# A change to a kernel

A Trainium2 kernel in raw Bass. Each change is traced through the code before it is run; then its result is given, and at the end why.

## The inputs

From the reference program:

~~~python
kernel_name = 'mk_gnn_resnorm_d2_gnn_r8_3e3e88'
~~~

The reference program's inputs, by name, type and shape:

~~~text
x: float32 [6250, 256]
src: int32 [200000]
dst: int32 [200000]
edge_attr_64: float32 [200000, 64]
edge_weight: float32 [200000]
L0_gnn_W_edge: float32 [64, 64]
L0_gnn_W_n2m: float32 [128, 256]
L0_gnn_Wq: float32 [128, 128]
L0_gnn_bq: float32 [128]
L0_gnn_Wk: float32 [128, 128]
L0_gnn_bk: float32 [128]
L0_gnn_Wv: float32 [128, 128]
L0_gnn_bv: float32 [128]
L0_gnn_We: float32 [128, 64]
L0_gnn_Wskip: float32 [128, 128]
L0_gnn_bskip: float32 [128]
L0_gnn_Wbeta: float32 [1, 384]
L0_gnn_W_m2n: float32 [256, 128]
L1_gnn_wq: float32 [256, 256]
L1_gnn_bq: float32 [256]
L1_gnn_wk: float32 [256, 256]
L1_gnn_bk: float32 [256]
L1_gnn_wv: float32 [256, 256]
L1_gnn_bv: float32 [256]
L1_gnn_ws: float32 [256, 256]
L1_gnn_bs: float32 [256]
L1_gnn_we: float32 [1, 1]
L1_gnn_be: float32 [1]
L1_gnn_g1: float32 [256]
L1_gnn_b1: float32 [256]
L1_gnn_g2: float32 [256]
L1_gnn_b2: float32 [256]
L1_gnn_w_ff1: float32 [256, 512]
L1_gnn_b_ff1: float32 [512]
L1_gnn_w_ff2: float32 [512, 256]
L1_gnn_b_ff2: float32 [256]
~~~

## The kernel

This version passes the check below. Parts that the changes do not touch are left out, as marked.

~~~python
from contextlib import ExitStack
import numpy as np
import concourse.bass as bass
from concourse import mybir
F32, BF16, I32 = mybir.dt.float32, mybir.dt.bfloat16, mybir.dt.int32
ALU = mybir.AluOpType
ACT = mybir.ActivationFunctionType
ENGINE = mybir.EngineType
AX = mybir.AxisListType
P = 128
N, E, D = 6250, 200000, 256
DM, DR, HEADS = 128, 64, 4
OUTC = DM // HEADS
NW = -(-N // P)
NP = NW * P
JT = 4
SUPER = JT * P
NS = -(-E // SUPER)
EP = NS * SUPER
CH = 8
NI = CH * JT
NC = -(-(NS + NW - 1) // CH)
NPAIR = NC * CH
SG = -(-NS // P)
BIG = 1e30
PLACES = 4
ACCS = 4
OHS = 4
LEAD = 5
SUMMED = (((), (), (0,), (1, 2), (3,), (4, 5), (6,), (7,)),
          ((), (), (0,), (1,), (2, 3), (4,), (5, 6), (7,)))
ONE_HOTS = ((), (), (2, 3), (4,), (5, 6), (7,), (), ())
SLOTS = 2 * CH
NO_NODE = 1 << 20
BY_DVE = 2
U = 4
EPS = 1e-5
def after(eng, sem, value):
    if not (isinstance(value, int) and value <= 0):
        eng.wait_ge(sem, value)
def stand_by(eng, gate, sem, value):
    if isinstance(value, int):
        after(eng, sem, value)
    else:
        eng.wait_ge(sem, value)
        eng.sem_inc(gate, 1)
def build(nc, a, out):
    ctx = ExitStack()
    with ctx:
        def sb(name, shape, dt=F32):
            return ctx.enter_context(nc.sbuf_tensor(name, shape, dt))
        def sem(name):
            return ctx.enter_context(nc.semaphore(name))
        def dram(name, shape, dt=F32):
            return nc.dram_tensor(name, shape, dt, kind="Internal").ap()
# ... lines 56 to 59 left out
        x1_d = dram("x1_d", (NP, D))
# ... lines 61 to 87 left out
        w_f1 = sb("w_f1", [P, 2, 2 * D])
        b_f1 = sb("b_f1", [P, 4])
        w_f2 = sb("w_f2", [P, 4, D])
# ... lines 91 to 110 left out
        ps = ctx.enter_context(nc.psum_tensor("ps", [P, 8, 512], F32))
# ... lines 112 to 119 left out
        rows = sb("rows", [P, SLOTS * JT * (D + 1)])
        space = [rows[:, b * CH * JT * (D + 1):(b + 1) * CH * JT * (D + 1)] for b in range(2)]
        kv_rows = rows[:, 0:SLOTS * JT * D].rearrange("p (s j n) -> p s j n", s=SLOTS, j=JT)
        x1_rows = rows[:, :].rearrange("p (s j n) -> p s j n", s=SLOTS, j=JT)
        HB = SUPER // 2
# ... lines 125 to 166 left out
        used = [0] * len(space)
        def slot_buffers(*shape):
            bufs = []
            for b in range(U):
                size, half = int(np.prod(shape)), b % len(space)
                buf = space[half][:, used[half]:used[half] + size]
                used[half] += size
                bufs.append(buf.rearrange("p (k n) -> p k n", n=shape[1]) if len(shape) == 2 else buf)
            return bufs
        def norm_buffers():
            return [slot_buffers(n) for n in (6, 2, 1, 1)]
        nrow, nacc, nsum, nres = slot_buffers(D), slot_buffers(D + 1), slot_buffers(D + 1), slot_buffers(D + 1)
        nT, nT2, nden = slot_buffers(4, P), slot_buffers(4, P), slot_buffers(HEADS)
        shared = list(used)
        nx, nh, nbig, nxr, nlow, nz = (slot_buffers(2, P), slot_buffers(D), slot_buffers(4 * DM), slot_buffers(DM),
                                       slot_buffers(D + 1), slot_buffers(8))
        norm_x1 = norm_buffers()
        nq = [msg_space[:, b * 512:b * 512 + 512].bitcast(BF16)[:, 0:3 * (D + 1)].rearrange("p (k n) -> p k n", k=3) for b in range(U)]
        used[:] = shared
        nskip, natt, nx2, nup, nffn, nagain, nend = [slot_buffers(D) for _ in range(7)]
        norm_att, norm_ffn, norm_end = norm_buffers(), norm_buffers(), norm_buffers()
# ... lines 188 to 198 left out
        phases = [0]
        def end_phase(eng, n):
            eng.drain().then_inc(s_phase, 1)
            eng.wait_ge(s_phase, 5 * n)
        def held(ap, slot):
            return ap[:, bass.ds(slot, 1), :, :].rearrange("p o j n -> p (o j) n")
        def load_row(engine, ap, low=None, top=None, because=None):
            return nc.values_load_multi_w_load_instructions(ap, engines=[engine], min_val=low, max_val=top,
                                                            skip_runtime_bounds_check_because=because)[1]
        def load_slots(engine, c):
            return zip(range(CH * c, CH * c + CH),
                       load_row(engine, slot_tab[0:1, CH * c:CH * c + CH], 0, SLOTS - 1, "the table holds t & 15"))
        def window(ap, w):
            return ap[bass.ds(w, 1)].rearrange("o p c -> (o p) c")
        def node_rows(ap, w):
            return ap[bass.ds(w * P, P), :]
        def slots(name):
            return [sem(f"{name}{b}") for b in range(U)]
        n0 = dict(load=slots("n0_loaded"), store=slots("n0_stored"), m=sem("n0_m"), mT=sem("n0_mT"),
                  big=sem("n0_projected"), kv=sem("n0_biased"))
        loaded = slots("n_loaded")
        n1 = dict(load=loaded, store=slots("n1_stored"), z=sem("n1_gate_sum"), en=sem("n1_gate_exp"),
                  mix=sem("n1_mixed"), tp=sem("n1_mixedT"), tc=sem("n1_mixedT_copied"), y=sem("n1_out"),
                  x1=sem("n1_x1"), xt=sem("n1_x1T"), xc=sem("n1_x1T_copied"),
                  q=sem("n1_qT"), qc=sem("n1_qT_copied"), qk=sem("n1_qk"), high=sem("n1_high"), low=sem("n1_low"), split=sem("n1_split"))
        def turns(b):
            return -(-(NW - b) // U)
        def loaded2(b, k):
            return 48 * (turns(b) + k)
        n2 = dict(load=loaded, store=slots("n2_stored"), mean=sem("n2_attention"), tp=sem("n2_T"),
                  tc=sem("n2_T_copied"), lin=sem("n2_linear"), x2=sem("n2_x2"),
                  xt=sem("n2_x2T"), xc=sem("n2_x2T_copied"), u=sem("n2_up"), g=sem("n2_gelu"), f=sem("n2_ffn"),
                  skip=sem("n2_skip"), up=sem("n2_x2_bias"), end=sem("n2_x1_bias"), res=sem("n2_result"))
        roots1 = [(sem("n1_var"), sem("n1_rstd")) + tuple(norm_x1)]
        roots2 = [(sem(f"n2_var{r}"), sem(f"n2_rstd{r}")) + tuple(bufs) for r, bufs in enumerate((norm_att, norm_ffn, norm_end))]
        def edge_sems(n):
            names = ("oht", "e", "q", "score", "masked", "turned", "pens", "ends", "arranged", "carries", "spreadback",
                     "landed", "full", "fullT", "below", "prob", "shrink_in", "shrink", "so_in", "so", "msg", "msgp", "agg",
                     "acc", "first", "added")
            s = {x: sem(f"l{n}_{x}") for x in names if n == 0 or x not in ("e", "added")}
            for x in ("gathered", "stored"):
                s[x] = [sem(f"l{n}_{x}{b}") for b in range(2)]
            return s
# ... lines 242 to 250 left out
        L0.s, L0.H, L0.D, L0.table, L0.q_d, L0.acc_d, L0.AW = s_l[0], HEADS, DM, kv_d, q0_d, acc0_d, DM + HEADS
        L1.s, L1.H, L1.D, L1.table, L1.q_d, L1.acc_d, L1.AW = s_l[1], 1, D, x1_d, q1_d, acc1_d, D + 1
# ... lines 253 to 255 left out
        L0.rows, L1.rows = kv_rows, x1_rows
# ... lines 257 to 260 left out
        for L in (L0, L1):
            L.R = NI * L.H
        def chunks(eng, emit):
            emit(0, 0, True, False)
            for c in range(1, NC):
                emit(c, c % 2, True, True)
            emit(NC, NC % 2, False, True)
        def loads_done(L, c, st):
            return L.loads_before + 16 * (CH // PLACES * c + st // PLACES + 1)
        def more(c, st):
            return not (isinstance(c, int) and CH * c + st >= NPAIR)
        def pipeline(eng, *items):
            def step(n):
                for item in items:
                    at = []
                    for stage, lag in item if isinstance(item, list) else [item]:
                        if 0 <= n - lag < NW:
                            k, b = divmod(n - lag, U)
                            at.append(stage(n - lag, b, k))
                    while isinstance(item, list) and at:
                        at = [stage for stage in at if next(stage, "ended") != "ended"]
                        eng.drain()
            lags = [lag for item in items for stage, lag in (item if isinstance(item, list) else [item])]
            for n in range(min(0, *lags), NW + max(lags)):
                step(n)
        def q_ps(L, b):
            if L.H == HEADS:
                return ps[:, 2 * b, :]
            return ps[:, 2 * b:2 * b + 2, :].rearrange("p k n -> p (k n)")
        def e_ps(b):
            return ps[:, 2 * b + 1, :]
        def agg_ps(L, b):
            return ps[:, 4 + b, 0:L.AW]
# ... lines 294 to 297 left out
        def _(sp):
            gate = sem("sp_gate")
            def wait(s, value):
                stand_by(sp, gate, s, value)
# ... lines 302 to 316 left out
            def n0_load(w, b, k):
                wait(n0["m"], w - U + 1)
                sp.dma_start(nx[b][:, :, :], a["xT"][:, :, bass.ds(w * P, P)]).then_inc(n0["load"][b], 16)
            def n0_store_q(w, b, k):
                wait(n0["kv"], w + 1)
                sp.dma_start(window(q0_d, w), nbig[b][:, 0:DM]).then_inc(n0["store"][b], 16)
            pipeline(sp, (n0_load, -3), (n0_store_q, 1))
            for b in range(U):
                sp.wait_ge(n0["store"][b], 48 * turns(b))
            sp.wait_ge(s_zst, 32)
            sp.wait_ge(s_tab, 1)
# ... lines 328 to 330 left out
                def free_idx(c):
                    wait(s["masked"], c - 1)
# ... lines 333 to 341 left out
                def keep_idx(c, par):
                    for st in range(CH):
                        wait(s_idx[st], 16 * (c + 1))
                    sp.dma_start(window(idx_d, c), idx[par][:, :, :].rearrange("p s j -> p (s j)")).then_inc(s_kept, 16)
                def load_idx_chunk(c, par):
                    wait(s_idx[0], L.idx_before + 16 * c)
                    sp.dma_start(idx[par][:, :, :].rearrange("p s j -> p (s j)"), window(idx_d, c)).then_inc(s_idx[0], 16)
# ... lines 349 to 363 left out
                def load_ahead(c, par, st):
                    g = CH * c + st
                    wait(s["q"], g - 1)
                    load_pair(g + 2, (par + (st + 2) // CH) % 2, (st + 2) % CH)
                def tell_landed(g):
                    even, odd = landing.pop(g)
                    sp.wait_ge(s["gathered"][0], even)
                    sp.wait_ge(s["gathered"][1], odd)
                    sp.sem_inc(s["landed"], 1)
# ... lines 373 to 403 left out
            def n1_load(w, b, k):
                wait(n1["x1"], w - U + 1)
                sp.dma_start(nacc[b][:, 0:L0.AW], window(acc0_d, sp.value_load(last_int[0:1, bass.ds(w, 1)]))).then_inc(n1["load"][b], 16)
                sp.dma_start(nxr[b][:, :], window(xr_d, w)).then_inc(n1["load"][b], 16)
                sp.dma_start(nrow[b][:, :], node_rows(a["x"], w)).then_inc(n1["load"][b], 16)
            def n1_store_x1(w, b, k):
                wait(n1["x1"], w + 1)
                sp.dma_start(node_rows(x1_d, w), nres[b][:, 0:D]).then_inc(n1["store"][b], 16)
            def n1_store_q(w, b, k):
                wait(n1["split"], w + 1)
                sp.dma_start(window(q1_d, w).rearrange("p (k n) -> p k n", k=3), nq[b][:, :, :])\
                  .then_inc(n1["store"][b], 16)
            pipeline(sp, (n1_load, -1), (n1_store_x1, 3), (n1_store_q, 4))
            for b in range(U):
                sp.wait_ge(n1["store"][b], 32 * turns(b))
            end_phase(sp, 3)
            edge_loads(L1)
            end_phase(sp, 4)
            def n2_load(w, b, k):
                wait(n2["tp"], w - U + 1)
                wait(n2["skip"], w - U + 1)
                wait(n2["load"][b], loaded2(b, k))
                sp.dma_start(nacc[b][:, :], window(acc1_d, sp.value_load(last_int[0:1, bass.ds(w, 1)]))).then_inc(n2["load"][b], 16)
                sp.dma_start(nrow[b][:, :], node_rows(x1_d, w)).then_inc(n2["load"][b], 16)
            def n2_load_again(w, b, k):
                wait(roots2[2][0], w - U + 1)
                wait(n2["load"][b], loaded2(b, k) + 32)
                sp.dma_start(nagain[b][:, :], node_rows(x1_d, w)).then_inc(n2["load"][b], 16)
            def n2_store(w, b, k):
                wait(n2["res"], w + 1)
                sp.dma_start(node_rows(out, w), nres[b][:, 0:D]).then_inc(n2["store"][b], 16)
            pipeline(sp, (n2_load, -2), (n2_load_again, 1), (n2_store, 6))
            for b in range(U):
                sp.wait_ge(n2["store"][b], 16 * turns(b))
        @block.gpsimd
        def _(pool):
            pool.iota(iota_row[:, :], [[1, P]], base=0, channel_multiplier=0, allow_small_or_imprecise_dtypes=True)
            pool.iota(iota_col[:, :], [[0, 1]], base=0, channel_multiplier=1, allow_small_or_imprecise_dtypes=True)
# ... lines 442 to 481 left out
            def gathers(L):
                s = L.s
                summed = s["msg" if L is L0 else "agg"]
                starts = {}
                for t in range(NS):
                    if t % 8 == LEAD - 1:
                        k = t - LEAD + 1
                        starts.update(zip(range(k, k + 8), load_row(ENGINE.Pool, start_tab[0:1, k:k + 8], 0, NPAIR)))
                    if t >= LEAD:
                        stand_by(pool, gate, s["score"], starts[t - LEAD + 1])
                    if t >= SLOTS:
                        stand_by(pool, gate, summed, starts.pop(t - SLOTS + 1))
                    after(pool, s["gathered"][t % 2], 64 * (t // 2))
                    for j in range(JT):
                        pool.indirect_dma_start(
                            out=L.rows[:, t % SLOTS, j, 0:D], out_offset=None, in_=L.table,
                            in_offset=bass.IndirectOffsetOnAxis(ap=src_all[:, t * JT + j:t * JT + j + 1], axis=0))\
                            .then_inc(s["gathered"][t % 2], 16)
            def root(norm):
                var_ready, rstd_ready, _, _, ve, rstd = norm
                def stage(w, b, k):
                    pool.wait_ge(var_ready, w + 1)
                    pool.tensor_tensor(rstd[b][:, :], ve[b][:, :], minus_half[:, :], ALU.pow).then_inc(rstd_ready, 1)
                return stage
            gathers(L0)
            end_phase(pool, 2)
            def n1_split(w, b, k):
                pool.wait_ge(n1["low"], w + 1)
                pool.tensor_copy(nq[b][:, 1, :], nlow[b][:, :])
                pool.drain()
                pool.tensor_tensor(nq[b][:, 2, :], nlow[b][:, :], nq[b][:, 1, :], ALU.subtract).then_inc(n1["split"], 1)
            pipeline(pool, (root(roots1[0]), 2), (n1_split, 4))
            end_phase(pool, 3)
            pool.memset(x1_rows[:, :, :, D], 1.0)
            pool.drain()
            gathers(L1)
            end_phase(pool, 4)
            def n2_skip(w, b, k):
                pool.wait_ge(n2["load"][b], loaded2(b, k) + 32)
                after(pool, roots2[0][0], w - U + 1)
                pool.tensor_tensor(nskip[b][:, :], nrow[b][:, :], rows1[:, BS, :], ALU.add).then_inc(n2["skip"], 1)
            def n2_x2_bias(w, b, k):
                pool.wait_ge(n2["x2"], w + 1)
                after(pool, roots2[1][0], w - U + 1)
                pool.tensor_tensor(nup[b][:, :], nx2[b][:, :], rows1[:, BF2, :], ALU.add).then_inc(n2["up"], 1)
            def n2_x1_bias(w, b, k):
                pool.wait_ge(n2["load"][b], loaded2(b, k + 1))
                pool.tensor_tensor(nagain[b][:, :], nagain[b][:, :], rows1[:, B2, :], ALU.add).then_inc(n2["end"], 1)
            pipeline(pool, (n2_skip, -1), (n2_x1_bias, 4), (n2_x2_bias, 2), (root(roots2[1]), 4), (root(roots2[0]), 1),
                     (root(roots2[2]), 5))
        @block.scalar
        def _(act):
            gate = sem("act_gate")
            def wait(s, value):
                stand_by(act, gate, s, value)
            act.wait_ge(s_iota, 2)
# ... lines 538 to 540 left out
            def n0_messagesT(w, b, k):
                wait(n0["m"], w + 1)
                wait(n0["big"], w - U + 1)
                act.activation(nT[b][:, 0, :], ps[:, 2 * b, 0:P], ACT.Copy).then_inc(n0["mT"], 1)
            def n0_store_kv(w, b, k):
                wait(n0["kv"], w + 1)
                act.dma_start(node_rows(kv_d, w), nres[b][:, 0:2 * DM]).then_inc(n0["store"][b], 16)
                act.dma_start(window(xr_d, w), nxr[b][:, :]).then_inc(n0["store"][b], 16)
            pipeline(act, (n0_messagesT, 0), (n0_store_kv, 1))
            end_phase(act, 1)
            def edge(L):
                s = L.s
                step_of = {}
                def load_row_of(g):
# ... lines 555 to 558 left out
                    if g % CH == 4:
                        wait(s["first"], g // CH + 1)
                    act.dma_start(dst_row[g % PLACES][:, :], a["dst_row"][bass.ds(step_of.pop(g), 1), :].partition_broadcast(P))\
                       .then_inc(s["ld_row"][g % PLACES], 16)
                def spread_nodes(c, st):
                    c, st = c + st // CH, st % CH
                    g = CH * c + st
                    wait(s["ld_row"][st % PLACES], loads_done(L, c, st))
                    wait(s["q"], g - PLACES + 1)
                    act.activation(L.oht[st % PLACES], dst_row[st % PLACES][:, :], ACT.Abs, scale=-1.0,
                                   bias=node_tab[:, bass.ds(g, 1)])
                def spread_nodes_end(c, st):
                    c, st = c + st // CH, st % CH
                    act.activation(L.oht[st % PLACES], L.oht[st % PLACES], ACT.Relu, scale=-1.0, bias=ones[:, 0:1])\
                       .then_inc(s["oht"], 1)
                    load_row_of(CH * c + st + 2)
                def edge_nodes(c, par, st, first=0):
                    for j in range(first, JT):
                        act.activation(oh[:, st % OHS, j, :], iota_row[:, :], ACT.Abs, scale=-1.0,
                                       bias=rel[par][:, st, j:j + 1])
                def weigh_nodes(par, st):
                    for j in range(BY_DVE, JT):
                        n, o = st * JT + j, oh[:, st % OHS, j, :]
                        i = act.activation(o, o, ACT.Relu, scale=prob_neg[par][:, n:n + 1], bias=prob[par][:, n, 0:1])
                    i.then_inc(s["msgp"], 1)
                def edge_nodes_end(first, count):
                    o = oh[:, first % OHS:first % OHS + count, :, :]
                    act.activation(o, o, ACT.Relu, scale=-1.0, bias=ones[:, 0:1])
                def messages(c, par, st):
                    wait(s["agg"], CH * c + st - OHS + 1)
                    act.activation(msg[st % OHS][:, :, :].rearrange("p j (h c) -> p j h c", h=HEADS)[:, :, :, OUTC],
                                   prob[par][:, st * JT:(st + 1) * JT, :], ACT.Copy).then_inc(s["msgp"], 1)
                def store(c, st):
                    g, b = CH * c + st, st % 2
                    after(act, s["acc"], g + 1)
                    after(act, s["stored"][b], 16 * (CH // 2 * c + st // 2))
                    act.dma_start(window(L.acc_d, g), acc[st % ACCS][:, 0:L.AW]).then_inc(s["stored"][b], 16)
# ... lines 596 to 665 left out
            def n1_gate(w, b, k):
                wait(n1["z"], w + 1)
                act.activation(nz[b][:, 3:4], nz[b][:, 0:1], ACT.Exp, scale=-1.0).then_inc(n1["en"], 1)
            def n1_mixedT(w, b, k):
                wait(n1["tp"], w + 1)
                act.activation(nT[b][:, 0, :], ps[:, 2 * b, 0:P], ACT.Copy).then_inc(n1["tc"], 1)
            def n1_x1T(w, b, k):
                wait(n1["xt"], w + 1)
                act.activation(nT[b][:, 2:4, :], ps[:, 2 * b, 0:2 * P].rearrange("p (k n) -> p k n", k=2), ACT.Copy)\
                   .then_inc(n1["xc"], 1)
            def n1_qT(w, b, k):
                wait(n1["q"], w + 1)
                for m in range(2):
                    i = act.activation(nT2[b][:, m, :], ps[:, 2 * b + 1, m * P:(m + 1) * P], ACT.Identity,
                                       bias=b_q1[:, m:m + 1])
                i.then_inc(n1["qc"], 1)
            def n1_high(w, b, k):
                wait(n1["qk"], w + 1)
                act.activation(nq[b][:, 0, :], ps[:, 2 * b, 0:D + 1], ACT.Copy, scale=D ** -0.5).then_inc(n1["high"], 1)
            pipeline(act, (n1_high, 4), (n1_x1T, 3), (n1_qT, 3), (n1_mixedT, 1), (n1_gate, 0))
            end_phase(act, 3)
            edge(L1)
            end_phase(act, 4)
            def n2_T(w, b, k):
                wait(n2["tp"], w + 1)
                act.activation(nT[b][:, :, :], ps[:, 2 * b, :].rearrange("p (k n) -> p k n", k=4), ACT.Copy)\
                   .then_inc(n2["tc"], 1)
            def n2_x2T(w, b, k):
                wait(n2["xt"], w + 1)
                act.activation(nT[b][:, 0:2, :], ps[:, 2 * b, 0:2 * P].rearrange("p (k n) -> p k n", k=2), ACT.Copy)\
                   .then_inc(n2["xc"], 1)
            def n2_gelu(w, b, k):
                wait(n2["u"], w + 1)
                for m in range(4):
                    i = act.activation(nT2[b][:, m, :], ps[:, 2 * b + 1, m * P:(m + 1) * P], ACT.Gelu_apprx_tanh,
                                       bias=b_f1[:, m:m + 1])
                i.then_inc(n2["g"], 1)
            pipeline(act, (n2_T, 0), (n2_gelu, 3), (n2_x2T, 2))
        @block.vector
        def _(v):
            v.wait_ge(s_iota, 1)
            v.tensor_scalar(ident[:, :], iota_row[:, :], iota_col[:, 0:1], None, ALU.is_equal)
            v.tensor_scalar(tri[:, :], iota_row[:, :], iota_col[:, 0:1], None, ALU.is_gt)
            v.memset(ones[:, :], 1.0)
# ... lines 710 to 782 left out
            def n0_bias(w, b, k):
                v.wait_ge(n0["big"], w + 1)
                after(v, n0["store"][b], 48 * k)
                proj = ps[:, 2 * b + 1, :]
                v.scalar_tensor_tensor(nbig[b][:, 0:DM], proj[:, 0:DM], OUTC ** -0.5, b_qkvs[:, 0:DM], ALU.mult, ALU.add)
                v.tensor_tensor(nres[b][:, 0:2 * DM], proj[:, DM:3 * DM], b_qkvs[:, DM:3 * DM], ALU.add)
                v.tensor_tensor(nxr[b][:, :], proj[:, 3 * DM:4 * DM], b_qkvs[:, 3 * DM:4 * DM], ALU.add)\
                 .then_inc(n0["kv"], 1)
            pipeline(v, (n0_bias, 1))
            end_phase(v, 1)
            def edge(L):
                s, H, R = L.s, L.H, L.R
                slot = {}
                def first_node(c, par):
                    v.wait_ge(s["ld_row"][0], loads_done(L, c, 0))
                    v.tensor_tensor(rel_first[par][0:H, :], dst_row[0][0:H, 0:1], base_tab[0:H, bass.ds(CH * c, 1)],
                                    ALU.subtract).then_inc(s["first"], 1)
                def add_edges(c, par, st):
                    b = st % 2
                    kv = held(kv_rows, slot[CH * c + st]).rearrange("p j (m n) -> p j m n", m=2)
                    v.wait_ge(s["landed"], CH * c + st + 1)
                    v.wait_ge(s["e"], CH * c + st + 1)
                    v.tensor_tensor(kv, kv, e_ps(b).rearrange("p (j n) -> p j n", j=JT).unsqueeze(2)
                                    .to_broadcast([P, JT, 2, DM]), ALU.add).then_inc(s["added"], 1)
                def products(c, par, st):
                    v.wait_ge(s["q"], CH * c + st + 1)
                    half = prod[:, :, st % 2 * DM:(st % 2 + 1) * DM]
                    v.tensor_tensor(half, held(kv_rows, slot[CH * c + st])[:, :, 0:DM],
                                    q_ps(L, st % 2).rearrange("p (j n) -> p j n", j=JT), ALU.mult)
                def scores_of(c, par, st):
                    v.tensor_reduce(score[par][:, st * JT:(st + 1) * JT, :],
                                    prod[:, :, st % 2 * DM:(st % 2 + 1) * DM]
                                    .rearrange("p j (h n) -> p j h n", h=HEADS), AX.X, ALU.add)\
                     .then_inc(s["score"], 1)
# ... lines 817 to 899 left out
                def subtract(c, par):
                    v.tensor_scalar(shrink_in[0:H, :], run_f[par][0:H, 0:1], full[0:H, 0:1], 0.0, ALU.subtract, ALU.min)\
                     .then_inc(s["shrink_in"], 1)
                    v.tensor_scalar(first_oh[0:H, :], iota_row[0:H, :], rel_first[par][0:H, 0:1], None, ALU.is_equal)
                    v.wait_ge(s["fullT"], c + 1)
                    v.tensor_tensor(below[:, 0:R], biased[:, :, 0:H].rearrange("p n h -> p (n h)") if H == HEADS else
                                    biased[:, :, 0], turn_ps[:, 2 * P:2 * P + R], ALU.subtract).then_inc(s["below"], 1)
                def shrink_first(c):
                    v.wait_ge(s["shrink"], c + 1)
                    v.scalar_tensor_tensor(shrink_d[0:H, 0:H], ident[0:H, 0:H], shrink[0:H, 0:1], ident[0:H, 0:H],
                                           ALU.mult, ALU.subtract).then_inc(s["so_in"], 1)
# ... lines 911 to 924 left out
                def shrink_sums(c):
                    v.wait_ge(s["so"], c + 1)
                    v.tensor_scalar(rescale[:, 0:H], so_ps[:, 0:H], 1.0, None, ALU.add)
                    v.drain()
                    v.tensor_tensor(acc_scaled[:, 0:L.AW].rearrange("p (h c) -> p h c", h=H),
                                    acc[(CH - 1) % ACCS][:, 0:L.AW].rearrange("p (h c) -> p h c", h=H),
                                    rescale[:, 0:H].unsqueeze(2).to_broadcast([P, H, L.AW // H]), ALU.mult)
                def accumulate(c, st):
                    g, b = CH * c + st, st % 2
                    old = acc_scaled if st == 0 else acc[(st - 1) % ACCS]
                    v.wait_ge(s["agg"], g + 1)
                    after(v, s["stored"][b], 16 * (CH // 2 * c + st // 2 - ACCS // 2 + 1))
                    v.scalar_tensor_tensor(acc[st % ACCS][:, 0:L.AW], old[:, 0:L.AW], keep_tab[:, bass.ds(g, 1)], agg_ps(L, b),
                                           ALU.mult, ALU.add).then_inc(s["acc"], 1)
# ... lines 939 to 951 left out
                    def sum_and_scan_tiles(c, par):
                        if L is L0 and not (isinstance(c, int) and c == 0):
                            accumulate(c - 1, CH - 1)
                        scan_tiles(c, par)
# ... lines 956 to 1001 left out
            def moments(h, b, norm):
                var_ready, _, stats, mv, ve, _ = norm
                yield
                v.bn_stats(stats[b][:, :], h)
                yield
                v.bn_aggr(mv[b][:, :], stats[b][:, :])
                yield
                v.tensor_scalar(ve[b][:, :], mv[b][:, 1:2], EPS, None, ALU.add).then_inc(var_ready, 1)
            def normal(out_, h, w, b, norm):
                _, rstd_ready, _, mv, _, rstd = norm
                v.wait_ge(rstd_ready, w + 1)
                return v.tensor_scalar(out_, h, mv[b][:, 0:1], rstd[b][:, 0:1], ALU.subtract, ALU.mult)
            def heads(ap):
                return ap.rearrange("p (h c) -> p h c", h=HEADS)
# ... lines 1016 to 1018 left out
            def n1_mean(w, b, k):
                v.wait_ge(n1["load"][b], 48 * (k + 1))
                sums = heads(nacc[b][:, 0:L0.AW])
                def gate_sum(m, part, z):
                    return v.tensor_tensor_reduce(out=mixed[b], in0=part, in1=w_gate[:, m, :], scale=1.0, scalar=z,
                                                  op0=ALU.mult, op1=ALU.add, accum_out=nz[b][:, m:m + 1])
# ... lines 1025 to 1034 left out
            def n1_mix(w, b, k):
                v.wait_ge(n1["en"], w + 1)
                v.tensor_scalar(nz[b][:, 4:5], nz[b][:, 3:4], 1.0, None, ALU.add)
                yield
                v.reciprocal(nz[b][:, 5:6], nz[b][:, 4:5])
                yield
                v.scalar_tensor_tensor(mixed[b], more_x[b], nz[b][:, 5:6], mean[b], ALU.mult, ALU.add)\
                 .then_inc(n1["mix"], 1)
            def n1_residual(w, b, k):
                v.wait_ge(n1["y"], w + 1)
                v.tensor_tensor(nh[b][:, :], nrow[b][:, :], ps[:, 2 * b + 1, 0:D], ALU.add)
                yield from moments(nh[b][:, :], b, roots1[0])
            def n1_norm(w, b, k):
                after(v, n1["store"][b], 32 * k)
                normal(nres[b][:, 0:D], nh[b][:, :], w, b, roots1[0]).then_inc(n1["x1"], 1)
                yield
            def n1_low(w, b, k):
                v.wait_ge(n1["high"], w + 1)
                after(v, n1["split"], w - U + 1)
                v.scalar_tensor_tensor(nlow[b][:, :], ps[:, 2 * b, 0:D + 1], D ** -0.5, nq[b][:, 0, :],
                                       ALU.mult, ALU.subtract).then_inc(n1["low"], 1)
                yield
            pipeline(v, [(n1_norm, 3), (n1_mix, 1), (n1_mean, 0), (n1_residual, 2), (n1_low, 4)])
            end_phase(v, 3)
            edge(L1)
            end_phase(v, 4)
            def n2_weights(w, b, k):
                v.wait_ge(n2["load"][b], loaded2(b, k) + 32)
                v.tensor_scalar(nden[b][:, 0:1], nacc[b][:, D:D + 1], 1e-12, None, ALU.max)
                yield
                v.reciprocal(nden[b][:, 1:2], nden[b][:, 0:1])
            def n2_mean(w, b, k):
                v.tensor_scalar(nsum[b][:, :], nacc[b][:, :], nden[b][:, 1:2], None, ALU.mult).then_inc(n2["mean"], 1)
                yield
                v.wait_ge(n2["skip"], w + 1)
                v.scalar_tensor_tensor(nskip[b][:, :], rows1[:, BV, :], nsum[b][:, D:D + 1], nskip[b][:, :],
                                       ALU.mult, ALU.add)
            def n2_attended(w, b, k):
                v.wait_ge(n2["lin"], w + 1)
                v.tensor_tensor(natt[b][:, :], nskip[b][:, :], ps[:, 2 * b + 1, 0:D], ALU.add)
                yield from moments(natt[b][:, :], b, roots2[0])
            def n2_norm1(w, b, k):
                _, rstd_ready, _, mv, _, rstd = roots2[0]
                v.scalar_tensor_tensor(nx2[b][:, :], natt[b][:, :], mv[b][:, 0:1], rows1[:, G1, :], ALU.subtract, ALU.mult)
                yield
                v.wait_ge(rstd_ready, w + 1)
                v.scalar_tensor_tensor(nx2[b][:, :], nx2[b][:, :], rstd[b][:, 0:1], rows1[:, B1, :], ALU.mult, ALU.add)\
                 .then_inc(n2["x2"], 1)
            def n2_forward(w, b, k):
                v.wait_ge(n2["f"], w + 1)
                v.wait_ge(n2["up"], w + 1)
                v.tensor_tensor(nffn[b][:, :], nup[b][:, :], ps[:, 2 * b, 0:D], ALU.add)
                yield from moments(nffn[b][:, :], b, roots2[1])
            def n2_norm2(w, b, k):
                _, rstd_ready, _, mv, _, rstd = roots2[1]
                v.scalar_tensor_tensor(nffn[b][:, :], nffn[b][:, :], mv[b][:, 0:1], rows1[:, G2, :], ALU.subtract, ALU.mult)
                yield
                v.wait_ge(rstd_ready, w + 1)
                v.wait_ge(n2["end"], w + 1)
                v.scalar_tensor_tensor(nend[b][:, :], nffn[b][:, :], rstd[b][:, 0:1], nagain[b][:, :], ALU.mult, ALU.add)
                yield from moments(nend[b][:, :], b, roots2[2])
            def n2_norm3(w, b, k):
                after(v, n2["store"][b], 16 * k)
                normal(nres[b][:, 0:D], nend[b][:, :], w, b, roots2[2]).then_inc(n2["res"], 1)
                yield
            pipeline(v, [(n2_forward, 4), (n2_mean, 0), (n2_norm1, 2), (n2_norm2, 5), (n2_norm3, 6), (n2_weights, -1), (n2_attended, 1)])
        @block.tensor
        def _(pe):
            gate = sem("pe_gate")
            def mm(out_, lhsT, rhs, first=True, last=True):
                return pe.matmul(out_, lhsT=lhsT, rhs=rhs, start=first, stop=last)
            pe.wait_ge(s_cst, 2)
# ... lines 1107 to 1118 left out
            pe.wait_ge(s_w, 16 * N_WEIGHTS)
            mm(ps[:, 7, 0:DM], w_edge[:, :], w_et[:, :]).then_inc(s_wcp, 1)
            pe.wait_ge(s_begun, 2)
            mm(ps[0:1, 3, 0:P], last_pair[:, 0:1], ident[:, :]).then_inc(s_pairs, 1)
            pe.wait_ge(s_tab, 1)
            pe.wait_ge(s_wc, 1)
            def n0_messages(w, b, k):
                pe.wait_ge(n0["load"][b], 16 * (k + 1))
                after(pe, n0["mT"], w - U + 1)
                for m in range(2):
                    i = mm(ps[:, 2 * b, 0:P], w_n2m[:, m, :], nx[b][:, m, :], m == 0, m == 1)
                i.then_inc(n0["m"], 1)
            def n0_project(w, b, k):
                pe.wait_ge(n0["mT"], w + 1)
                after(pe, n0["kv"], w - U + 1)
                mm(ps[:, 2 * b + 1, :], nT[b][:, 0, :], w_qkvs[:, :]).then_inc(n0["big"], 1)
            pipeline(pe, (n0_messages, 0), (n0_project, 1))
            end_phase(pe, 1)
            def edge(L):
# ... lines 1138 to 1148 left out
                def queries_ready(c, st):
                    pe.wait_ge(s["ld_q"][st % PLACES], loads_done(L, c, st))
                    pe.wait_ge(s["oht"], CH * c + st + 1)
# ... lines 1152 to 1163 left out
                def bias_products(par, st):
                    if L is L1:
                        for j in range(JT):
                            n = st * JT + j
                            i = mm(qb_ps[par][:, 3 * n:3 * (n + 1)], L.oht[st % PLACES][:, j * P:(j + 1) * P],
                                   L.qw[st % PLACES][:, D::D + 1])
                        if st != 1:
                            i.then_inc(s["q"], 1)
                def turn(c):
                    stand_by(pe, gate, s["masked"], c + 1)
                    sc = biased[:, :, 0:H].rearrange("p n h -> p (n h)") if H == HEADS else biased[:, :, 0]
                    pn = pen[:, :, 0:H].rearrange("p n h -> p (n h)") if H == HEADS else pen[:, :, 0]
                    pe.transpose(turn_ps[0:R, 0:P], sc, ident[:, :])
                    pe.transpose(turn_ps[0:R, P:2 * P], pn, ident[:, :]).then_inc(s["turned"], 1)
                def arrange(c):
                    stand_by(pe, gate, s["ends"], c + 1)
                    mm(arr_ps[0:H, :], sel_h[H][0:R, :], spread[0:R, :, :].rearrange("p m n -> p (m n)"))\
                        .then_inc(s["arranged"], 1)
                def carry_back(c):
                    stand_by(pe, gate, s["carries"], c + 1)
                    mm(back_ps[0:R, :], sel_ht[H][0:H, 0:R], carry[0:H, :, :].rearrange("p m n -> p (m n)"))\
                        .then_inc(s["spreadback"], 1)
                def turn_back(c):
                    stand_by(pe, gate, s["full"], c + 1)
                    pe.transpose(turn_ps[:, 2 * P:2 * P + R], full[0:R, :], ident[0:R, 0:R]).then_inc(s["fullT"], 1)
                def shrink_first(c):
                    stand_by(pe, gate, s["so_in"], c + 1)
                    mm(so_ps[:, 0:H], first_oh[0:H, :], shrink_d[0:H, 0:H]).then_inc(s["so"], 1)
                def back(c, par, st):
                    g, b = CH * c + st, st % 2
# ... lines 1194 to 1250 left out
            def n1_mixedT(w, b, k):
                pe.wait_ge(n1["mix"], w + 1)
                pe.transpose(ps[:, 2 * b, 0:P], nbig[b][:, DM:2 * DM], ident[:, :]).then_inc(n1["tp"], 1)
            def n1_out(w, b, k):
                pe.wait_ge(n1["tc"], w + 1)
                mm(ps[:, 2 * b + 1, 0:D], nT[b][:, 0, :], w_m2n[:, :]).then_inc(n1["y"], 1)
            def n1_x1T(w, b, k):
                pe.wait_ge(n1["x1"], w + 1)
                for m in range(2):
                    i = pe.transpose(ps[:, 2 * b, m * P:(m + 1) * P], nres[b][:, m * P:(m + 1) * P], ident[:, :])
                i.then_inc(n1["xt"], 1)
            def n1_qT(w, b, k):
                pe.wait_ge(n1["xc"], w + 1)
                for f in range(2):
                    for m in range(2):
                        i = mm(ps[:, 2 * b + 1, f * P:(f + 1) * P], w_q1[:, m, f * P:(f + 1) * P], nT[b][:, 2 + m, :],
                               m == 0, m == 1)
                i.then_inc(n1["q"], 1)
            def n1_qk(w, b, k):
                pe.wait_ge(n1["qc"], w + 1)
                for m in range(2):
                    i = mm(ps[:, 2 * b, 0:D + 1], nT2[b][:, m, :], w_k1t[:, m, :], m == 0, m == 1)
                i.then_inc(n1["qk"], 1)
# ... lines 1274 to 1276 left out
            end_phase(pe, 4)
            def n2_T(w, b, k):
                pe.wait_ge(n2["mean"], w + 1)
                for m in range(4):
                    part = nsum[b] if m < 2 else nrow[b]
                    i = pe.transpose(ps[:, 2 * b, m * P:(m + 1) * P], part[:, m % 2 * P:(m % 2 + 1) * P], ident[:, :])
                i.then_inc(n2["tp"], 1)
            def n2_lin(w, b, k):
                pe.wait_ge(n2["tc"], w + 1)
                for m in range(4):
                    i = mm(ps[:, 2 * b + 1, 0:D], nT[b][:, m, :], (w_v1 if m < 2 else w_s1)[:, m % 2, :], m == 0, m == 3)
                i.then_inc(n2["lin"], 1)
            def n2_x2T(w, b, k):
                pe.wait_ge(n2["x2"], w + 1)
                for m in range(2):
                    i = pe.transpose(ps[:, 2 * b, m * P:(m + 1) * P], nx2[b][:, m * P:(m + 1) * P], ident[:, :])
                i.then_inc(n2["xt"], 1)
            def n2_up(w, b, k):
                pe.wait_ge(n2["xc"], w + 1)
                for f in range(4):
                    for m in range(2):
                        i = mm(ps[:, 2 * b + 1, f * P:(f + 1) * P], w_f1[:, m, f * P:(f + 1) * P], nT[b][:, m, :],
                               m == 0, m == 1)
                i.then_inc(n2["u"], 1)
            def n2_down(w, b, k):
                pe.wait_ge(n2["g"], w + 1)
                for m in range(4):
                    i = mm(ps[:, 2 * b, 0:D], nT2[b][:, m, :], w_f2[:, m, :], m == 0, m == 3)
                i.then_inc(n2["f"], 1)
            pipeline(pe, (n2_T, 0), (n2_up, 3), (n2_lin, 0), (n2_down, 3), (n2_x2T, 2))
N_WEIGHTS = 17
def kernel(x, src, dst, edge_attr_64, edge_weight, **w):
    import concourse.bacc as bacc
    from concourse.bass_utils import run_bass_kernel_spmd
    def arr(v):
        return np.asarray(v)
    def halves(m):
        m = arr(m)
        return m.reshape(-1, P, m.shape[1]).transpose(1, 0, 2)
    x, src, dst = arr(x), arr(src), arr(dst)
    xp = np.zeros((NP, D), x.dtype)
    xp[:N] = x
    def padded(v, fill):
        p = np.full((EP,) + v.shape[1:], fill, v.dtype)
        p[:E] = v
        return p
    def tiles(v):
        return v.reshape(NS, JT, P).transpose(0, 2, 1)
    dstp = padded(dst, NO_NODE)
    before = np.full(EP, -1, dst.dtype)
    before[1:] = dstp[:-1]
    ew = padded(arr(edge_weight), 0).view(np.int32)
    idx = np.concatenate([tiles(v) for v in (dstp, before, ew)], axis=2)
    sched = np.zeros((SG * P, 3), dst.dtype)
    sched[:, 1] = -P
    sched[:, 2] = -1
    lasts = [min(SUPER * (t + 1), E) - 1 for t in range(NS)]
    sched[:NS, 0] = dst[::SUPER]
    sched[:NS, 1] = dst[lasts]
    sched[1:NS, 2] = dst[lasts[:-1]]
    sched = sched.reshape(SG, P, 3).transpose(1, 0, 2)
    k1t = np.concatenate([arr(w["L1_gnn_wk"]).T, arr(w["L1_gnn_bk"])[:, None]], axis=1)
    arrays = {
        "xT": xp.T.reshape(2, P, NP).transpose(1, 0, 2), "x": xp, "idx": idx, "src": tiles(padded(src, 0)).transpose(1, 0, 2).reshape(P, NS * JT), "dst_row": dstp.reshape(NS, SUPER),
        "ea2": np.concatenate([padded(arr(edge_attr_64), 0).reshape(NS, 2, 2, P, DR).transpose(0, 2, 4, 1, 3).reshape(NS, P, 2 * P),
                               np.zeros((1, P, 2 * P), np.float32)]),
        "sched": sched,
        "w_n2m": halves(arr(w["L0_gnn_W_n2m"]).T),
        "w_qkvs": np.concatenate([arr(w["L0_gnn_" + n]).T for n in ("Wq", "Wk", "Wv", "Wskip")], axis=1),
        "b_qkvs": np.concatenate([arr(w["L0_gnn_" + n]) for n in ("bq", "bk", "bv", "bskip")])[None],
        "w_edge": np.concatenate([arr(w["L0_gnn_W_edge"])] * 2, axis=1), "w_et": arr(w["L0_gnn_We"]).T, "w_beta": arr(w["L0_gnn_Wbeta"]),
        "w_m2n": arr(w["L0_gnn_W_m2n"]).T, "w_q1": halves(w["L1_gnn_wq"]),
        "b_q1": arr(w["L1_gnn_bq"]).reshape(2, P).T, "w_k1t": halves(k1t), "w_v1": halves(w["L1_gnn_wv"]),
        "w_s1": halves(w["L1_gnn_ws"]), "w_f1": halves(w["L1_gnn_w_ff1"]), "b_f1": arr(w["L1_gnn_b_ff1"]).reshape(4, P).T,
        "w_f2": halves(w["L1_gnn_w_ff2"]),
        "rows1": np.concatenate([arr(w["L1_gnn_" + n]) for n in ("bv", "bs", "g1", "b1", "g2", "b2", "b_ff2")])[None],
        "we_be": np.concatenate([arr(w["L1_gnn_we"]).reshape(-1), arr(w["L1_gnn_be"])])[None],
    }
    arrays = {n: np.ascontiguousarray(v) for n, v in arrays.items()}
    nc = bacc.Bacc("TRN2", target_bir_lowering=False, num_devices=1, dynamic_dma_scratch_size=32768)
    aps = {n: nc.dram_tensor("in_" + n, v.shape, mybir.dt.from_np(v.dtype), kind="ExternalInput").ap()
           for n, v in arrays.items()}
    out = nc.dram_tensor("out", (NP, D), F32, kind="ExternalOutput").ap()
    build(nc, aps, out)
    r = run_bass_kernel_spmd(nc, [{"in_" + n: v for n, v in arrays.items()}], core_ids=[0])
    return r.results[0]["out"][:N]
~~~

## The check

Each version is built for the chip and then run in the instruction-level simulator with its race detector on. The run must end, and the outputs must be finite and agree with the reference within bounds. A version can fail by a data race, a semaphore race, a deadlock, NaN or inf, wrong values, a read of memory that it has not written, or a refusal by the build. The simulator fills memory that was never written with NaN and refuses most reads of bytes that still belong to an earlier tile.

## Change 1, to the kernel above

~~~diff
--- before.py
+++ after.py
@@ -176,7 +176,12 @@
         def norm_buffers():
             return [slot_buffers(n) for n in (6, 2, 1, 1)]
         nrow, nacc, nsum, nres = slot_buffers(D), slot_buffers(D + 1), slot_buffers(D + 1), slot_buffers(D + 1)
+        at_T, at_T2 = used[0], used[0] + U // 2 * 4 * P
         nT, nT2, nden = slot_buffers(4, P), slot_buffers(4, P), slot_buffers(HEADS)
+        def of_pair(at, b, m):
+            both = rows[:, :].rearrange("p (h n) -> p h n", h=len(space))
+            first = at + (b // 2 * 4 + m) * P
+            return both[:, :, first:first + P]
         shared = list(used)
         nx, nh, nbig, nxr, nlow, nz = (slot_buffers(2, P), slot_buffers(D), slot_buffers(4 * DM), slot_buffers(DM),
                                        slot_buffers(D + 1), slot_buffers(8))
@@ -224,10 +229,13 @@
         def turns(b):
             return -(-(NW - b) // U)
         def loaded2(b, k):
-            return 48 * (turns(b) + k)
+            return 48 * turns(b) + 32 * (k + 1)
+        def again2(b, k):
+            return 16 * (turns(b) + k + 1)
         n2 = dict(load=loaded, store=slots("n2_stored"), mean=sem("n2_attention"), tp=sem("n2_T"),
                   tc=sem("n2_T_copied"), lin=sem("n2_linear"), x2=sem("n2_x2"),
                   xt=sem("n2_x2T"), xc=sem("n2_x2T_copied"), u=sem("n2_up"), g=sem("n2_gelu"), f=sem("n2_ffn"),
+                  again=n0["load"], read=n1["z"], centre=n1["en"],
                   skip=sem("n2_skip"), up=sem("n2_x2_bias"), end=sem("n2_x1_bias"), res=sem("n2_result"))
         roots1 = [(sem("n1_var"), sem("n1_rstd")) + tuple(norm_x1)]
         roots2 = [(sem(f"n2_var{r}"), sem(f"n2_rstd{r}")) + tuple(bufs) for r, bufs in enumerate((norm_att, norm_ffn, norm_end))]
@@ -269,20 +277,26 @@
             return L.loads_before + 16 * (CH // PLACES * c + st // PLACES + 1)
         def more(c, st):
             return not (isinstance(c, int) and CH * c + st >= NPAIR)
-        def pipeline(eng, *items):
+        def pipeline(eng, *items, group=1):
             def step(n):
                 for item in items:
                     at = []
                     for stage, lag in item if isinstance(item, list) else [item]:
-                        if 0 <= n - lag < NW:
-                            k, b = divmod(n - lag, U)
-                            at.append(stage(n - lag, b, k))
+                        for w in range(group * (n - lag), group * (n - lag + 1)):
+                            if 0 <= w < NW:
+                                k, b = divmod(w, U)
+                                at.append(stage(w, b, k))
                     while isinstance(item, list) and at:
                         at = [stage for stage in at if next(stage, "ended") != "ended"]
                         eng.drain()
             lags = [lag for item in items for stage, lag in (item if isinstance(item, list) else [item])]
-            for n in range(min(0, *lags), NW + max(lags)):
+            for n in range(min(0, *lags), -(-NW // group) + max(lags)):
                 step(n)
+        def ends_pair(w):
+            return w % 2 == 1 or w == NW - 1
+        def up_ps(w, b, f):
+            bank = 4 * (b // 2) + 1 + 2 * (f // 2)
+            return ps[:, bank, f % 2 * D:f % 2 * D + (w % 2 + 1) * P].rearrange("p (h n) -> p h n", n=P)
         def q_ps(L, b):
             if L.H == HEADS:
                 return ps[:, 2 * b, :]
@@ -422,17 +436,15 @@
             def n2_load(w, b, k):
                 wait(n2["tp"], w - U + 1)
                 wait(n2["skip"], w - U + 1)
-                wait(n2["load"][b], loaded2(b, k))
                 sp.dma_start(nacc[b][:, :], window(acc1_d, sp.value_load(last_int[0:1, bass.ds(w, 1)]))).then_inc(n2["load"][b], 16)
                 sp.dma_start(nrow[b][:, :], node_rows(x1_d, w)).then_inc(n2["load"][b], 16)
             def n2_load_again(w, b, k):
                 wait(roots2[2][0], w - U + 1)
-                wait(n2["load"][b], loaded2(b, k) + 32)
-                sp.dma_start(nagain[b][:, :], node_rows(x1_d, w)).then_inc(n2["load"][b], 16)
+                sp.dma_start(nagain[b][:, :], node_rows(x1_d, w)).then_inc(n2["again"][b], 16)
             def n2_store(w, b, k):
                 wait(n2["res"], w + 1)
                 sp.dma_start(node_rows(out, w), nres[b][:, 0:D]).then_inc(n2["store"][b], 16)
-            pipeline(sp, (n2_load, -2), (n2_load_again, 1), (n2_store, 6))
+            pipeline(sp, (n2_load, -2), (n2_load_again, 1), (n2_store, 4), group=2)
             for b in range(U):
                 sp.wait_ge(n2["store"][b], 16 * turns(b))
         @block.gpsimd
@@ -517,7 +529,7 @@
             gathers(L1)
             end_phase(pool, 4)
             def n2_skip(w, b, k):
-                pool.wait_ge(n2["load"][b], loaded2(b, k) + 32)
+                pool.wait_ge(n2["load"][b], loaded2(b, k))
                 after(pool, roots2[0][0], w - U + 1)
                 pool.tensor_tensor(nskip[b][:, :], nrow[b][:, :], rows1[:, BS, :], ALU.add).then_inc(n2["skip"], 1)
             def n2_x2_bias(w, b, k):
@@ -525,10 +537,10 @@
                 after(pool, roots2[1][0], w - U + 1)
                 pool.tensor_tensor(nup[b][:, :], nx2[b][:, :], rows1[:, BF2, :], ALU.add).then_inc(n2["up"], 1)
             def n2_x1_bias(w, b, k):
-                pool.wait_ge(n2["load"][b], loaded2(b, k + 1))
+                pool.wait_ge(n2["again"][b], again2(b, k))
                 pool.tensor_tensor(nagain[b][:, :], nagain[b][:, :], rows1[:, B2, :], ALU.add).then_inc(n2["end"], 1)
-            pipeline(pool, (n2_skip, -1), (n2_x1_bias, 4), (n2_x2_bias, 2), (root(roots2[1]), 4), (root(roots2[0]), 1),
-                     (root(roots2[2]), 5))
+            pipeline(pool, (n2_x2_bias, 1), (root(roots2[1]), 2), (root(roots2[2]), 3), (n2_x1_bias, 2), (root(roots2[0]), 0),
+                     (n2_skip, -2), group=2)
         @block.scalar
         def _(act):
             gate = sem("act_gate")
@@ -695,12 +707,18 @@
                 act.activation(nT[b][:, 0:2, :], ps[:, 2 * b, 0:2 * P].rearrange("p (k n) -> p k n", k=2), ACT.Copy)\
                    .then_inc(n2["xc"], 1)
             def n2_gelu(w, b, k):
-                wait(n2["u"], w + 1)
-                for m in range(4):
-                    i = act.activation(nT2[b][:, m, :], ps[:, 2 * b + 1, m * P:(m + 1) * P], ACT.Gelu_apprx_tanh,
-                                       bias=b_f1[:, m:m + 1])
-                i.then_inc(n2["g"], 1)
-            pipeline(act, (n2_T, 0), (n2_gelu, 3), (n2_x2T, 2))
+                if not ends_pair(w):
+                    return
+                wait(n2["u"], w // 2 + 1)
+                for f in range(4):
+                    act.activation(of_pair(at_T2, b, f)[:, 0:w % 2 + 1, :], up_ps(w, b, f), ACT.Gelu_apprx_tanh,
+                                   bias=b_f1[:, f:f + 1]).then_inc(n2["g"], 1)
+            def n2_norm3(w, b, k):
+                wait(n2["centre"], NW + w + 1)
+                wait(n2["store"][b], 16 * k)
+                act.activation(nres[b][:, 0:D], nend[b][:, :], ACT.Identity, scale=norm_end[3][b][:, 0:1],
+                               bias=nden[b][:, 2:3]).then_inc(n2["res"], 1)
+            pipeline(act, (n2_T, 0), (n2_x2T, 1), (n2_norm3, 4), (n2_gelu, 1), group=2)
         @block.vector
         def _(v):
             v.wait_ge(s_iota, 1)
@@ -1059,7 +1077,7 @@
             edge(L1)
             end_phase(v, 4)
             def n2_weights(w, b, k):
-                v.wait_ge(n2["load"][b], loaded2(b, k) + 32)
+                v.wait_ge(n2["load"][b], loaded2(b, k))
                 v.tensor_scalar(nden[b][:, 0:1], nacc[b][:, D:D + 1], 1e-12, None, ALU.max)
                 yield
                 v.reciprocal(nden[b][:, 1:2], nden[b][:, 0:1])
@@ -1083,7 +1101,7 @@
             def n2_forward(w, b, k):
                 v.wait_ge(n2["f"], w + 1)
                 v.wait_ge(n2["up"], w + 1)
-                v.tensor_tensor(nffn[b][:, :], nup[b][:, :], ps[:, 2 * b, 0:D], ALU.add)
+                v.tensor_tensor(nffn[b][:, :], nup[b][:, :], ps[:, 2 * b + 1, 0:D], ALU.add).then_inc(n2["read"], 1)
                 yield from moments(nffn[b][:, :], b, roots2[1])
             def n2_norm2(w, b, k):
                 _, rstd_ready, _, mv, _, rstd = roots2[1]
@@ -1091,13 +1109,17 @@
                 yield
                 v.wait_ge(rstd_ready, w + 1)
                 v.wait_ge(n2["end"], w + 1)
+                after(v, n2["res"], w - U + 1)
                 v.scalar_tensor_tensor(nend[b][:, :], nffn[b][:, :], rstd[b][:, 0:1], nagain[b][:, :], ALU.mult, ALU.add)
                 yield from moments(nend[b][:, :], b, roots2[2])
-            def n2_norm3(w, b, k):
-                after(v, n2["store"][b], 16 * k)
-                normal(nres[b][:, 0:D], nend[b][:, :], w, b, roots2[2]).then_inc(n2["res"], 1)
-                yield
-            pipeline(v, [(n2_forward, 4), (n2_mean, 0), (n2_norm1, 2), (n2_norm2, 5), (n2_norm3, 6), (n2_weights, -1), (n2_attended, 1)])
+            def n2_centre(w, b, k):
+                _, rstd_ready, _, mv, _, rstd = roots2[2]
+                v.wait_ge(rstd_ready, w + 1)
+                v.scalar_tensor_tensor(nden[b][:, 2:3], mv[b][:, 0:1], -1.0, rstd[b][:, 0:1], ALU.mult, ALU.mult)\
+                 .then_inc(n2["centre"], 1)
+                yield
+            pipeline(v, [(n2_norm1, 1), (n2_centre, 4), (n2_mean, -1)], [(n2_forward, 2), (n2_norm2, 3)],
+                     [(n2_attended, 0), (n2_weights, -2)], group=2)
         @block.tensor
         def _(pe):
             gate = sem("pe_gate")
@@ -1283,6 +1305,8 @@
                 i.then_inc(n2["tp"], 1)
             def n2_lin(w, b, k):
                 pe.wait_ge(n2["tc"], w + 1)
+                if w >= U:
+                    pe.wait_ge(n2["read"], NW + w - U + 1)
                 for m in range(4):
                     i = mm(ps[:, 2 * b + 1, 0:D], nT[b][:, m, :], (w_v1 if m < 2 else w_s1)[:, m % 2, :], m == 0, m == 3)
                 i.then_inc(n2["lin"], 1)
@@ -1292,18 +1316,20 @@
                     i = pe.transpose(ps[:, 2 * b, m * P:(m + 1) * P], nx2[b][:, m * P:(m + 1) * P], ident[:, :])
                 i.then_inc(n2["xt"], 1)
             def n2_up(w, b, k):
+                if not ends_pair(w):
+                    return
                 pe.wait_ge(n2["xc"], w + 1)
                 for f in range(4):
                     for m in range(2):
-                        i = mm(ps[:, 2 * b + 1, f * P:(f + 1) * P], w_f1[:, m, f * P:(f + 1) * P], nT[b][:, m, :],
+                        i = mm(up_ps(w, b, f), w_f1[:, m, f * P:(f + 1) * P], of_pair(at_T, b, m)[:, 0:w % 2 + 1, :],
                                m == 0, m == 1)
                 i.then_inc(n2["u"], 1)
             def n2_down(w, b, k):
-                pe.wait_ge(n2["g"], w + 1)
                 for m in range(4):
-                    i = mm(ps[:, 2 * b, 0:D], nT2[b][:, m, :], w_f2[:, m, :], m == 0, m == 3)
+                    pe.wait_ge(n2["g"], w // 2 * 4 + max(m + 1, 2)) if w % 2 == 0 else None
+                    i = mm(ps[:, 2 * b + 1, 0:D], nT2[b][:, m, :], w_f2[:, m, :], m == 0, m == 3)
                 i.then_inc(n2["f"], 1)
-            pipeline(pe, (n2_T, 0), (n2_up, 3), (n2_lin, 0), (n2_down, 3), (n2_x2T, 2))
+            pipeline(pe, (n2_T, 0), (n2_x2T, 1), (n2_lin, 0), (n2_up, 1), (n2_down, 1), group=2)
 N_WEIGHTS = 17
 def kernel(x, src, dst, edge_attr_64, edge_weight, **w):
     import concourse.bacc as bacc
~~~

### Trace

1. The hunks in order.
- `at_T`, `at_T2`, `of_pair`: a view of `rows` over both halves at the offsets of `nT`, `nT2`.
- `loaded2` counts 32 per turn; new `again2`; `again`, `read`, `centre` reuse `n0["load"]`, `n1["z"]`, `n1["en"]`.
- `pipeline` gets `group`; `ends_pair`; `up_ps` uses odd banks.
- SP: two waits on `n2["load"]` go; `nagain` load counts on `again`.
- Pool: new wait values and lags.
- ACT: `n2_gelu` per pair, four increments of `g`; `n2_norm3` moves here.
- DVE: `n2_forward` reads bank `2*b+1`, increments `read`; `n2_norm2` waits `res`; new `n2_centre` writes `nden[b][:, 2:3]`.
- PE: `n2_lin` waits `read`; `n2_up` per pair; `n2_down` writes bank `2*b+1`, waits `g` only for even w.

2. Offsets. NW = 49, pairs 0..24, pair 24 holds only w = 48 (b = 0). A half is 32·257 = 8224 elements, and `rows` is two of them. `nT[b]` lies in half b%2 at `at_T + (b//2)*512`; `nT2[b]` starts 1024 later. `of_pair` gives `at + (b//2*4 + m)*128` in both halves, so index h is `nT[2*(b//2)+h][:, m, :]`. The later step of 8224 elements stays inside one row of `rows`. Output width is 256 or 128, within a bank.

3. Reused semaphores. `n0["load"][b]` ends phase 0 at `16*turns(b)`, so `again2(0,0)` = 16·14 = 224 is 208 plus one DMA. `loaded` ends n1 at `48*turns(b)`, plus 32 per turn now. `n1["en"]` is incremented once per w and ends at 49. The increment of `n1["z"]` sits in the left-out part of `n1_mean`; the printed `wait(n1["z"], w + 1)` implies 49. These agree with `NW + ...`.

4. Can a load wait be met by the next turn's DMA? Load w+4 waits `tp` and `skip` ≥ w+1. `skip` w follows Pool's wait; `tp` w follows `mean` w, which follows DVE's wait in `n2_weights`. For `again`, load w+4 waits `roots2[2][0]` ≥ w+1, after `n2_norm2`'s wait on `end` w. Both removed waits are thereby covered.

5. Program orders, in pairs, at step n. PE: T(n), x2T(n-1), lin(n), up(n-1), down(n-1). ACT: T(n), x2T(n-1), norm3(n-4), gelu(n-1). DVE: [norm1(n-1), centre(n-4), mean(n+1)], [forward(n-2), norm2(n-3)], [attended(n), weights(n+2)]. Pool: x2_bias(n-1), root1(n-2), root2(n-3), x1_bias(n-2), root0(n), skip(n+2). SP: load(n+2), again(n-1), store(n-4).

6. Deadlock? DVE weights(n+2) needs load(n+2), which waits `tp` of pair n; PE T(n) needs mean(n) from DVE step n-1. PE lin(n) needs `read` of pair n-2, DVE list 2 of step n, which needs down(n-2) from PE step n-1; attended(n) comes after. norm2(n-3) waits `res` of pair n-5, ACT step n-1, needing centre from DVE step n-1 and store(n-7) from SP step n-3. SP again(n-1) waits var2(n-3), DVE step n; x1_bias(n-1) consumes it in Pool step n+1, and norm2(n-1) in DVE step n+2. Pool root1(n-2), root2(n-3) wait on list 2 of DVE step n, which needs x2_bias(n-2), root1(n-3), x1_bias(n-3) from Pool step n-1. SP store(n-4) needs ACT step n. No cycle appears.

7. Odd banks. Pair 0 uses banks 1 and 3. `up_ps`: f = 0,1 in bank 1 (columns 0:256, 256:512), f = 2,3 in bank 3. up(0) waits `xc` ≥ 2, which follows `x2`, `n2_norm1` and so both `n2_attended` reads. Groups f = 0 and f = 1 run one after the other, each closed before the next `start`.

8. Does `n2_down` write a bank that gelu still reads? For w = 0 the waits on `g` are 2, 2, 3, 4: the first write to bank 1 comes after f = 0,1 are read, and ACT then reads only bank 3. For w = 1 there is no wait, but PE has passed `g` ≥ 4 earlier in its stream, so bank 3 is free and `nT2[1]` is complete. For w = 48: waits 98..100, gelu total 25·4 = 100, and `u` ≥ 25 matches 25 increments. ACT's queue is strict FIFO per the Trainium skill, "PSUM — Partial Sum Buffer", so each count names one instruction. lin(w+4) rewrites the bank behind `read` ≥ NW+w+1.

9. Even banks. T(p) writes `2*b` after x2T(p-2) was copied: PE step p-1 ran up(p-2) behind `xc`. x2T(p) follows lin(p), which waited `tc`. These close.

10. `nT[b]`. ACT T(p+2) overwrites it behind `tp`(p+2), PE step p+2, issued after up(p) in step p+1; the same page states that matmuls complete in program order, and down(p) also waited on `g`, hence on `u`. ACT x2T(p) follows `xt`, after lin(p). `nT2`: gelu(p+2) waits `u`(p+2), after lin(p+3)'s and lin(p+2)'s `read` waits, the latter covering down(p).

11. ACT `n2_norm3(p)` at step p+4 reads `nend[b]`, `norm_end[3][b]`, `nden[b][:, 2:3]`. `norm_end[3]` is `rstd`: buffers are (stats, mv, ve, rstd). `centre` follows DVE's wait on `rstd_ready` and the `nend` write. The value is x·rstd − mean·rstd, equal to `normal`. `nend` is rewritten by norm2(p+2) behind `res` ≥ w−U+1. `rstd` is rewritten by root2(p+2) after var2(p+2), which follows that same wait. `nden[:, 2:3]` is rewritten by centre(p+2) in DVE step p+6, later still; `n2_weights` touches only columns 0:2 of the 4. `nres` waits `store[b]` ≥ 16k, and the next store waits on `res`.

12. DVE buffers with distance two pairs. `mv` of norm_end: centre(p) in list 1 of step p+4, rewritten in step p+5. `nffn`: forward(p+2) writes at step p+4, norm2(p) reads last at p+3. norm_ffn `mv`, `rstd`: read at step p+3, rewritten from p+4. `natt`: norm1(p) at p+1, attended(p+2) at p+2. `nden` 0:2: weights(p+2) at step p, mean(p) at p−1. The reciprocal and the second op of `n2_mean` are each followed by the drain after the round that ends the stage.

13. Is `nsum[b]` rewritten while PE reads it? mean(p+2) follows weights(p+2), whose load waited `tp`(p). `nx2`: norm1(p+2) at step p+3 follows forward(p) at p+2, which waited `up` and `f`. `nskip`, `nup`: Pool waits on var0, var1 of w−U. `ve` of each norm: rewritten after DVE waited the matching `rstd_ready` (var2(p+2) at p+5 after centre(p) at p+4). `nagain`: load waits var2(w−U).

14. `nrow` and `nacc`: readers are Pool skip, PE T, and DVE mean's first op, all before `tp`/`skip`. Operands: the two-dimensional free pattern on the matmul output and moving operand, and pointer scale with pointer bias on ACT, are legal forms by the access-pattern rules; the builder's own checks on the former are not visible.

15. No fault was found. The riskiest new access is `n2_down` for odd w writing bank `2*b+1` without a wait of its own; the line `pe.wait_ge(n2["g"], w // 2 * 4 + max(m + 1, 2))` at m = 3 of the even partner closes it. The version is expected to pass.

Verdict before the run: it passes the check (chance of passing: 77 in 100).

### Result

The version passed the check. It also gave the right result on a Trainium2 chip.

## Why change 1 passed

A near version failed with a data race:

~~~text
PsumBankConflict: PSUM bank conflict (core 0): PE WRITE(ps) and the earlier Activation READ(ps) both use PSUM bank 1, partitions 0-31, and nothing orders them: the earlier instruction is Activation instruction #8591 and engine PE is only synchronized with Activation instructions through #8590.
Prior Instruction I-78422 : ACT Activation out=[dt.float32@rows_set+3206:[[16448, 128], [8224, 2], [1, 128]]] in=[dt.float32@ps_set+768:[[4096, 128], [1, 256]], dt.float32@b_f1_set+1:[[4, 128], [1, 1]], 1, 0] func=ActivationFunctionType.Gelu_apprx_tanh  update:S[n2_gelu]++1
[cut]
~~~

From that version to this one:

~~~diff
--- before.py
+++ after.py
@@ -1327,5 +1327,5 @@
             def n2_down(w, b, k):
                 for m in range(4):
-                    pe.wait_ge(n2["g"], w // 2 * 4 + m + 1) if w % 2 == 0 else None
+                    pe.wait_ge(n2["g"], w // 2 * 4 + max(m + 1, 2)) if w % 2 == 0 else None
                     i = mm(ps[:, 2 * b + 1, 0:D], nT2[b][:, m, :], w_f2[:, m, :], m == 0, m == 3)
                 i.then_inc(n2["f"], 1)
~~~

The weakest place is PSUM bank 1. `up_ps` puts f = 0 in columns 0:256 and f = 1 in columns 256:512 of that bank, `n2_gelu` reads them in two instructions, and `n2_down` then writes `ps[:, 2 * b + 1, 0:D]` in the same bank. The deciding rule is in the Trainium skill, "PSUM — Partial Sum Buffer": two engines on one bank and quadrant collide even at disjoint columns. The message applies the same rule.

The line `pe.wait_ge(n2["g"], w // 2 * 4 + max(m + 1, 2))` holds the first matmul until both reads of the bank have ended. The waits at m = 2 and 3 then free bank 3 for the odd partner.

The near version waits for `m + 1`, which at m = 0 covers only f = 0. Its message names I-78422, with bias `b_f1_set+1` and input `ps_set+768` = 512 + 256, which is f = 1 in bank 1. The output `rows_set+3206` is `at_T2` + 128, with `at_T2` = 512 + 3·514 + 1024 = 3078. PE is synchronized only through #8590, likely f = 0, and the PE write is likely the m = 0 matmul of `n2_down`. A chip run of the near version: not run.

The trace in hindsight. Step 8 decided it: the waits 2, 2, 3, 4 put the first write to bank 1 after the reads of f = 0 and 1. Step 15 ranked the odd-w write riskiest; the near run shows the even-w wait at m = 0 as the exposed one.

Step 14 is false in "readers are Pool skip, PE T, and DVE mean's first op": `n2_weights` also reads `nacc[b][:, D:D + 1]`. That read precedes `mean` and `tp`, so the finding stands.

Step 3 rested on left-out lines for `n1["z"]` ending at 49. Step 14 left the builder's acceptance of the two-dimensional matmul patterns open. The pass settles both.

To carry over. When a matmul output moves into a PSUM bank that another engine reads in several instructions, check that the wait before the first matmul counts every read of that bank, including reads of columns the matmul does not write.
